# A change to a kernel

A Trainium2 kernel in raw Bass. Each change is traced through the code before it is run; then its result is given, and at the end why.

## The inputs

The reference program's inputs, by name, type and shape:

~~~text
L0_attn_x: float32 [4, 1024, 512]
L0_attn_Wq: float32 [512, 512]
L0_attn_Wk: float32 [512, 512]
L0_attn_Wv: float32 [512, 512]
L0_attn_Wo: float32 [512, 512]
L0_attn_rms_w: float32 [512]
L0_ffn_W_syn: float32 [2048, 512]
L0_ffn_b_syn: float32 [2048]
L0_ffn_W_out: float32 [512, 2048]
L0_ffn_b_out: float32 [512]
L0_ffn_gamma: float32 [512]
L0_ffn_beta: float32 [512]
~~~

## The kernel

This version passes the check below. Parts that the changes do not touch are left out, as marked.

~~~python
from contextlib import ExitStack
import concourse.bass as bass
from concourse import mybir
F32 = mybir.dt.float32
F16 = mybir.dt.float16
BF16 = mybir.dt.bfloat16
I32 = mybir.dt.int32
ALU = mybir.AluOpType
ACT = mybir.ActivationFunctionType
AX = mybir.AxisListType
P = 128
E = 512
H, DH = 16, 32
HG = H // 4
N = 2048
KB = E // P
NB = N // P
TOPK = max(1, int(N * (1.0 - 0.9)))
NT = 32
CHUNKS = 8
# ... lines 21 to 26 stand in the diff
AIM = 19.5
SEGS = 16
SEG = N // SEGS
# ... lines 30 to 33 left out
def build(nc, x, Wq, Wk, Wv, Wo, rms_w, W_syn, b_syn, W_out, b_out, gamma, beta,
          t_rot, t_dmask, t_qdec, t_kdec, t_rc, t_keep, t_ident, t_iota, out):
    ctx = ExitStack()
    with ctx:
        def sb(name, shape, dt):
            return ctx.enter_context(nc.sbuf_tensor(name, shape, dt))[:]
        def pb(name):
            return ctx.enter_context(nc.psum_tensor(name, [P, 512], F32))[:]
        def sem(name):
            return ctx.enter_context(nc.semaphore(name))
# ... lines 44 to 50 stand in the diff
        kdec = sb("kdec", [P, H], F32)
        rc = sb("rc", [P, CHUNKS, HG], F32)
        keep = sb("keep", [P, CHUNKS], F32)
        ident = sb("ident", [P, P], F32)
# ... lines 55 to 60 stand in the diff
        bet = sb("bet", [P, E], F32)
# ... lines 62 to 67 stand in the diff
        qkst = area2[:, 4096:6144].bitcast(F16).rearrange("p (m h c) -> p m h c", m=2, h=H)
        qk = area2[:, 0:2048].rearrange("p (r n) -> p r n", r=2)
        v = sb("v", [P, 2, E], F32)
        Pr = sb("Pr", [P, 2, 4, P], F32)
        unused = Pr.rearrange("p r j c -> p (r j c)").bitcast(F16)
        pair_c = sb("pair_c", [P, 2 * E], F32)
        qTd = pair_c[:, 0:E].rearrange("p (g c) -> p g c", g=HG)
# ... lines 75 to 77 left out
        xr = sb("xr", [P, RING, E], F32)
# ... lines 79 to 82 left out
        aT = pair_a[:, 0:E].rearrange("p (g c) -> p g c", g=HG)
# ... lines 84 to 89 left out
        cand = sb("cand", [P, 2, SEGS * 8], F32)
# ... lines 91 to 96 left out
        def col(name, n=1):
            k = names.setdefault(name, sum(m for m in widths.values()))
            widths.setdefault(name, n)
            return c[:, k:k + n]
        widths = {}
        mv, ve, r256, nm = col("mv", 2), col("ve"), col("r256"), col("nm")
        mvD, veD, rD = col("mvD", 2), col("veD"), col("rD")
        mrD = col("mrD")
        veR, rstdR = col("veR"), col("rstdR")
        mhalf, half = col("mhalf"), col("half")
        nt0, nt1, pre, nt2, t2 = (col(k) for k in ("nt0", "nt1", "pre", "nt2", "t2"))
        s1, s2, s3, rank, val, m8, fail, thr = (col(k) for k in ("s1", "s2", "s3", "rank", "val", "m8", "fail", "thr"))
        ndh, off, vq = col("ndh"), col("off"), col("vq")
# ... lines 110 to 121 stand in the diff
        syn_in = [woutT32[:, 0:N], woutT32[:, N:2 * N], area1[:, 0:N], area1[:, N:2 * N]]
        out_in = [area1[:, 3 * N:4 * N], area1[:, 3 * N:4 * N], syn_in[0], syn_in[1]]
        qkv_in = area2.rearrange("p (m b d) -> p m b d", m=3, b=KB)
        free_x, free_xn = (r[:, 3:5, :].rearrange("p a n -> p (a n)").bitcast(F16) for r in (xr, xn))
# ... lines 126 to 130 left out
        p_av, p_ffn, p_wo = pb("p_av"), pb("p_ffn"), pb("p_wo")
        SCORES = [1, 2, 0, 1]
        flips = {1: [sbank[1], sbank[2], p_av, p_ffn], 3: [sbank[1], sbank[2], p_av, p_ffn]}
        rowsums = {"syn": p_wo[:, 8:12], "out": p_wo[:, 16:20]}
        S = {k: sem(k) for k in (
            *(f"{w}_loaded{q}" for w in ("syn", "out") for q in range(4)), *(f"qkv_loaded{m}" for m in range(3)),
            "synT0", "synT2", "syn_flip", "syn_flat", *(f"outT{q}" for q in range(4)),
# ... lines 138 to 148 stand in the diff
            "ffn_done", "y_ready", "yst", "rD_ready", "yn_ready", "yg_ready", "out_ready", "out_stored", "seed", "passed")}
        block = ctx.enter_context(nc.Block())
# ... lines 151 to 155 left out
        def wait(eng, name, tile, per, n):
            value = tile.n * per + n
            if value <= 0:
                return
            eng.wait_ge(S[name], value)
        def apart(eng):
            eng.sem_inc(S["passed"], 1)
        def slot(ring, t):
            return ring[:, t.n % RING, :]
# ... lines 165 to 171 left out
        def _(sp):
# ... lines 173 to 176 left out
            def load(dst, src, name):
                sp.dma_start(dst, src).then_inc(S[name], 16)
            def load_x(n):
                load(xr[:, n, :], x[n * P:(n + 1) * P, :], f"x_loaded{n % 2}")
            def load_biases():
                load(rot, t_rot, "rot_loaded")
                load(boutx, rows(b_out, E), "b_loaded")
                load(bet, rows(beta, E), "b_loaded")
                load(bs16, b_syn.rearrange("(p a) -> p a", p=P), "b_loaded")
            def load_tables():
                load(gb, rows(b_syn, N), "rows_loaded")
                load(gam, rows(gamma, E), "rows_loaded")
                for dst, src in ((qdec, t_qdec), (kdec, t_kdec), (rc, t_rc), (keep, t_keep), (iota, t_iota)):
# ... lines 190 to 196 stand in the diff
                wait(sp, "z_done", a, 4, -4)
                sp.dma_start_transpose(xT[:, a.par], xhl.rearrange("p a n -> p (a n)")).then_inc(S["xT_ready"], 16)
            def qk_transposed(b):
                for m, name in enumerate(("qST", "kST")):
# ... lines 201 to 207 left out
            def prologue():
                load_x(0)
                load(ident, t_ident, "ident_loaded")
                for m, W in enumerate((Wq, Wk, Wv)):
                    load(qkv_in[:, m], W.rearrange("(b p) n -> p b n", p=P), f"qkv_loaded{m}")
# ... lines 213 to 216 left out
                x_transposed(Tile(0, 1))
# ... lines 218 to 226 stand in the diff
                sp.wait_ge(S["syn_sign"], 2)
                load(out_in[3], wt[:, 3, :], "out_loaded3")
# ... lines 229 to 231 left out
                sp.wait_ge(S["out_abs"], 1)
                load(out_in[1], wt[:, 1, :], "out_loaded1")
            def out_transpose(q, n):
                sp.wait_ge(S["out_tern"], n)
                sp.dma_start_transpose(woutT[:, :, q * P:(q + 1) * P], out_t[q]).then_inc(S[f"outT{q}"], 16)
            def step(sp, i, p):
# ... lines 238 to 256 left out
                if nxt and nxt.n >= 4:
                    wait(sp, "out_ready", nxt, 1, -RING + 1)
                    sp.dma_start(slot(xr, nxt), x[nxt.n * P:(nxt.n + 1) * P, :]).then_inc(S[f"x_loaded{nxt.par}"], 16)
# ... lines 260 to 270 left out
        def _(act):
            def sums(w, parts):
                for q in parts:
                    act.wait_ge(S[f"{w}_loaded{q}"], 16)
                    n = 4 * (w == "out") + q
                    if w == "out":
                        act.wait_ge(*(S["syn_flip"], 8) if q == 0 else (S["out_abs"], (2, 3, 1).index(q) + 1))
                    else:
                        act.wait_ge(*(S["qkv_abs"], 3) if q == 0 else (S["syn_abs"], q))
                    nc.scalar.activation(signs_b, (out_in if w == "out" else syn_in)[q], ACT.Abs,
                                         accum_out=pc[:, n:n + 1]).then_inc(S[f"{w}_abs"], 1)
            def sign(w, src, dst, thr):
                act.wait_ge(S[f"{w}_thr"], 1)
                nc.scalar.activation(dst, src, ACT.Sign, bias=thr, scale=BELOW).then_inc(S[f"{w}_sign"], 1)
            def qkv_sums(m):
# ... lines 286 to 288 left out
                nc.scalar.activation(signs_b, qkv_in[:, m].rearrange("p b d -> p (b d)"), ACT.Abs,
                                     accum_out=pc[:, 24 + m:25 + m]).then_inc(S["qkv_abs"], 1)
            def qkv_high(m):
# ... lines 292 to 297 stand in the diff
            def qkv_out(b, m):
                wait(act, "qkv_done", b, 3, m + 1)
                if m == 0:
                    wait(act, "kv_done", b, 1, -1)
                    wait(act, "vd_ready", b, 1, -1)
                dst = qk[:, b.par, m * E:(m + 1) * E] if m < 2 else v[:, b.par, :]
                nc.scalar.activation(dst, proj[(b.par + m) % 2], ACT.Copy,
                                     scale=QS / (WS * XS)).then_inc(S["qkv_out"], 1)
# ... lines 306 to 315 left out
            def qk_high(b):
                for m in range(2):
# ... lines 318 to 320 left out
                    nc.scalar.activation(qks[:, m, :, 0:2 + m:1 + m, :], src.unsqueeze(2).to_broadcast([P, H, 2, DH]),
                                         ACT.Copy).then_inc(S["qk_hi"], 1)
            def syn_flat(q):
                for g in range(4):
                    act.wait_ge(S["syn_flip"], 2 * q - 2 + g + 1)
                    nc.scalar.activation(wsynT[:, 4 * q + g].rearrange("p k t -> p (k t)"), flips[q][g],
                                         ACT.Copy).then_inc(S["syn_flat"], 1)
            def prologue():
# ... lines 329 to 344 left out
                qkv_out(first, 2)
# ... lines 346 to 351 stand in the diff
                sign("syn", syn_in[3], syn_other[3], syn_thr[1])
# ... lines 353 to 357 left out
            def step(act, i, p):
                a, b, t, u, d = (stage(i, p, k) for k in (2, 1, 0, -1, -2))
                tile0 = t and t.n == 0
# ... lines 361 to 367 stand in the diff
                                             ACT.Copy).then_inc(S["stateD_ready"], 1)
# ... lines 369 to 375 left out
                if u:
# ... lines 377 to 380 left out
                    nc.scalar.activation(hl[:, 0, :], masked, ACT.Copy).then_inc(S["hi_ready"], 1)
                if b and not (b.n < 3):
                    qkv_out(b, 0)
                if t:
                    if not tile0:
# ... lines 386 to 391 stand in the diff
                    wait(act, "nt_step", t, 5, 5)
                    nc.scalar.activation(unused, z[:, t.par, :], ACT.Sign, bias=nt2, scale=BELOW,
# ... lines 394 to 396 left out
                elif b:
# ... lines 398 to 400 left out
                if t and t.n == 1:
# ... lines 402 to 408 stand in the diff
                    wait(act, "yst", d, 4, 4)
                    nc.scalar.activation(y, y, ACT.Identity, scale=rD, bias=mrD).then_inc(S["yn_ready"], 1)
                if t:
# ... lines 412 to 418 stand in the diff
                if b:
                    qk_high(b)
                if tile0:
                    sign("out", out_in[2], signs_b, out_thr[1])
                    act.wait_ge(S["synT0"], 16)
                    sign("out", out_in[2], out_t[2], out_thr[0])
                    qkv_out(Tile(1, 0), 0)
                    act.wait_ge(S["out_tern"], 2)
                    sign("out", out_in[1], signs_b, out_thr[1])
                    qkv_out(Tile(1, 0), 1)
                    sign("out", out_in[1], out_t[1], out_thr[0])
# ... lines 430 to 432 left out
        def _(pool):
# ... lines 434 to 442 stand in the diff
                wait(pool, "xn_ready", a, 1, 1)
                wait(pool, "xh_ready", a, 1, 1)
                nc.gpsimd.tensor_tensor(xhl[:, 1, :], slot(xn, a), xhl[:, 0, :], ALU.subtract).then_inc(S["xl_ready"], 1)
            def biases(a):
                wait(pool, "xl_ready", a, 1, 1)
                nc.gpsimd.tensor_tensor(slot(xn, a), slot(xn, a), boutx, ALU.add).then_inc(S["xnb_ready"], 1)
                nc.gpsimd.tensor_tensor(slot(xr, a), slot(xr, a), bet, ALU.add).then_inc(S["beta_added"], 1)
            def rotary(b):
# ... lines 451 to 463 left out
                nc.gpsimd.tensor_tensor(q4[:, :, :, 0:8], q4[:, :, :, 0:8], r4, ALU.add).then_inc(S["rot_step"], 1)
            def qk_low(b):
                for m in range(2):
                    wait(pool, "qk_hi", b, 2, m + 1)
                    nc.gpsimd.tensor_tensor(qks[:, m, :, 2 - m, :],
                                            qk[:, b.par, m * E:(m + 1) * E].rearrange("p (h d) -> p h d", h=H),
                                            qks[:, m, :, 0, :], ALU.subtract).then_inc(S["qk_lo"], 1)
            def prologue():
# ... lines 472 to 484 left out
                pool.wait_ge(S["spread"], 1)
                nc.gpsimd.tensor_tensor(pc[:, 55:56], pc[:, 52:53], half, ALU.pow).then_inc(S["spread_root"], 1)
            def step(pool, i, p):
                a, b, t, u, d = (stage(i, p, k) for k in (2, 1, 0, -1, -2))
                if u:
                    wait(pool, "veR_ready", u, 1, 1)
                    nc.gpsimd.tensor_tensor(rstdR, veR, mhalf, ALU.pow).then_inc(S["rstdR_ready"], 1)
                if t:
                    wait(pool, "qkv_out", t, 3, 3)
                    wait(pool, "kv_done", t, 1, 0)
                    if t.n == 0:
                        pool.wait_ge(S["tables_loaded"], 5 * 16)
                    nc.gpsimd.tensor_tensor(vd.rearrange("p (h e) -> p h e", h=H),
                                            v[:, t.par, :].rearrange("p (h e) -> p h e", h=H),
                                            kdec.unsqueeze(2).to_broadcast([P, H, DH]), ALU.mult).then_inc(S["vd_ready"], 1)
                if t:
# ... lines 501 to 503 left out
                    nc.gpsimd.tensor_tensor(kvs.rearrange("p (g e) -> p g e", g=HG), state.rearrange("p (g e) -> p g e", g=HG),
                                            k.unsqueeze(2).to_broadcast([P, HG, DH]), ALU.mult).then_inc(S["kvs_ready"], 1)
# ... lines 506 to 508 left out
                if u and not (u.n >= NT - 2):
                    wait(pool, "hi_ready", u, 1, 1)
                    wait(pool, "loT", u, 16, 0)
# ... lines 512 to 517 stand in the diff
                    wait(pool, "yst", d, 4, 3)
                    nc.gpsimd.tensor_tensor(rD, veD, mhalf, ALU.pow).then_inc(S["rD_ready"], 1)
# ... lines 520 to 526 left out
                if t:
                    wait(pool, "sq_ready", t, 1, 1)
                    nc.gpsimd.tensor_tensor(sq[:, 0:2, :], sq[:, 0:2, :], sq[:, 2:4, :], ALU.add).then_inc(S["sq_sum"], 1)
                    wait(pool, "sq_sum", t, 2, 1)
                    nc.gpsimd.tensor_tensor(sq[:, 0, :], sq[:, 0, :], sq[:, 1, :], ALU.add).then_inc(S["sq_sum"], 1)
                if d:
                    wait(pool, "yg_ready", d, 1, 1)
                    wait(pool, "att_added", d, 1, 1)
                    wait(pool, "out_stored", d, 16, 0)
                    nc.gpsimd.tensor_tensor(o, y, slot(xr, d), ALU.add).then_inc(S["out_ready"], 1)
# ... lines 537 to 541 left out
        def _(pe):
            after = {(1, 0): ("qkv_out", 2), (1, 1): ("qkv_out", 3), (0, 3): ("qkv_out", 6), (0, 4): ("qkv_out", 5),
                     (1, 3): ("z_out", 4), (1, 4): ("z_out", 3)}
            def row_flipped(k):
# ... lines 546 to 554 stand in the diff
                                 stop=True).then_inc(S["row_all"], 1)
            def sums_spread(w):
                pe.wait_ge(S[f"{w}_abs"], 4)
                c0 = 0 if w == "syn" else 4
                nc.tensor.matmul(rowsums[w], ones, pc[:, c0:c0 + 4], start=True, stop=True).then_inc(S[f"{w}_sum"], 1)
            def syn_flipped(q):
                for g in range(4):
                    if q == 3:
                        pe.wait_ge(S["syn_flat"], g + 1)
                    for k in range(KB):
                        at = slice(g * E + k * P, g * E + (k + 1) * P)
                        for n, signs in enumerate((syn_other[q], syn_t[q])):
                            pe.wait_ge(S["syn_sign"], q - 1 + n + 1)
                            last = nc.tensor.matmul(flips[q][g][:, k * P:(k + 1) * P], signs[:, at], ident16,
                                                    start=n == 0, stop=n == 1)
                    last.then_inc(S["syn_flip"], 1)
            def projection(b, n, between=None):
# ... lines 572 to 580 left out
                if n < 3:
                    halves = ((0, 0), (1, 0), (0, 1)) if b.n == 0 else ((0, 0), (0, 1), (1, 0))
                    terms = [(k, l, w) for l, w in halves for k in range(KB)] if b.n == 0 else [
# ... lines 584 to 595 left out
                for m, (k, w) in enumerate(pairs):
# ... lines 597 to 600 left out
                    last = nc.tensor.matmul(bank, xT[:, b.par, k, :], w, start=m == 0, stop=m == len(pairs) - 1)
                last.then_inc(S["qkv_done" if n < 3 else "z_done"], 1)
            def q_transposed(t):
                wait(pe, "rot_step", t, 4, 4)
                wait(pe, "veR_ready", t, 1, 0)
                for g in range(HG):
                    last = nc.tensor.transpose(sbank[0][:, g * P:(g + 1) * P],
                                               qk[:, t.par, g * P:(g + 1) * P], ident)
                last.then_inc(S["qT_done"], 1)
# ... lines 610 to 616 stand in the diff
                row_spread(1)
                def third_row():
                    row_flipped(2)
                    row_spread(2)
                projection(first, 0, third_row)
                projection(first, 1)
                projection(first, 2)
                row_flipped(3)
# ... lines 625 to 630 stand in the diff
                pe.wait_ge(S["ident16_ready"], 1)
                syn_flipped(1)
# ... lines 633 to 636 left out
            def step(pe, i, p):
                b, t, u, d = (stage(i, p, k) for k in (1, 0, -1, -2))
                def scores(g):
# ... lines 640 to 649 left out
                    for j in range(4):
                        h = 4 * g + j
                        last = nc.tensor.matmul(sbank[SCORES[g]][:, j * P:(j + 1) * P], qkst[0:96, 1, h, :],
                                                qkst[0:96, 0, h, :], start=True, stop=True)
                    last.then_inc(S["scores_done"], 1)
                def values(g):
                    wait(pe, "P_ready", t, 4, g + 1)
                    for j in range(4):
                        h = 4 * g + j
                        last = nc.tensor.matmul(p_av[32 * j:32 * j + 32, g * P:(g + 1) * P],
                                                v[:, t.par, h * DH:(h + 1) * DH], Pr[:, g % 2, j, :],
                                                start=False, stop=g == HG - 1, skip_group_check=True)
                    last.then_inc(S["av_done"], 1)
                def failures():
                    wait(pe, "fail_ready", u, 1, 1)
# ... lines 665 to 671 stand in the diff
                    if d.n == 0:
                        for q in range(4):
                            pe.wait_ge(S[f"outT{q}"], 16)
                    for k in range(2 * NB):
# ... lines 676 to 679 left out
                        last = nc.tensor.matmul(p_ffn, hT[:, k, :], woutT[:, k % NB, :], start=k == 0,
                                                stop=k == 2 * NB - 1)
                    last.then_inc(S["ffn_done"], 1)
                if d and not (d.n >= NT - 2):
                    network(d, failures)
                elif u:
                    failures()
                if t and t.n > 1:
                    q_transposed(t)
# ... lines 689 to 694 stand in the diff
                    wait(pe, "qTd_ready", t, 1, 1)
                    wait(pe, "stateD_ready", t, 4, 4)
                    wait(pe, "sq_ready", t, 1, 0)
                    for g in range(HG):
                        last = nc.tensor.matmul(p_av[:, g * P:(g + 1) * P], stateD[:, g, :], qTd[:, g, :],
                                                start=g == 0, stop=False, skip_group_check=True)
                    last.then_inc(S["inter_done"], 1)
                    scores(0)
                    scores(1)
                    scores(2)
# ... lines 705 to 716 stand in the diff
                if t:
# ... lines 718 to 727 left out
                if t:
                    wait(pe, "vd_ready", t, 1, 1)
                    wait(pe, "P_ready", t, 4, 2)
                    for h in range(H):
                        g, j = h // 4, h % 4
                        last = nc.tensor.matmul(sbank[2][32 * j:32 * j + 32, g * DH:(g + 1) * DH],
                                                qk[:, t.par, E + h * DH:E + (h + 1) * DH],
                                                vd[:, h * DH:(h + 1) * DH], start=True, stop=True)
                    last.then_inc(S["kv_done"], 1)
# ... lines 737 to 740 left out
                if t:
                    wait(pe, "sq_sum", t, 2, 2)
                    wait(pe, "P_ready", t, 4, 3)
                    nc.tensor.matmul(sbank[0][:, 0:1], sq[:, 0, :], ones[:, 0:1], start=True, stop=True).then_inc(S["ss_done"], 1)
# ... lines 745 to 749 left out
        def _(dve):
            done = [0]
            def then(ins):
                done[0] += 1
                ins.then_inc(S["seed"], 1)
                dve.wait_ge(S["seed"], done[0])
            def pow2(dst, src):
                then(nc.vector.tensor_scalar(dst.bitcast(I32), src.bitcast(I32), 0x7F800000, None, ALU.bitwise_and))
            def ternary(w, src, dst, scratch, thr):
                then(nc.vector.tensor_scalar(scratch, src, thr[0], 2.0, ALU.is_gt, ALU.mult))
                then(nc.vector.tensor_scalar(dst, src, thr[1], 2.0, ALU.is_lt, ALU.mult))
                nc.vector.tensor_tensor(dst, scratch, dst, ALU.subtract).then_inc(S[f"{w}_tern"], 1)
            def ternary_of_signs(w, dst, other, n):
                dve.wait_ge(S[f"{w}_sign"], n)
# ... lines 764 to 770 stand in the diff
                bound, pow_, scale = pc[:, 27 + m:28 + m], pc[:, 33 + m:34 + m], pc[:, 36 + m:37 + m]
                then(nc.vector.tensor_scalar(bound, p_wo[:, m:m + 1], 1e-30, None, ALU.max))
                pow2(pow_, bound)
                then(nc.vector.reciprocal(scale, pow_))
                nc.vector.tensor_scalar(scale, scale, WS, None, ALU.mult).then_inc(S["qkv_scale"], 1)
            def qkv_weights():
                row_topped(0)
# ... lines 778 to 784 left out
                row_topped(2)
# ... lines 786 to 788 left out
                then(nc.vector.tensor_tensor(ppp, pc[:, 33:34], pc[:, 34:35], ALU.mult))
                then(nc.vector.tensor_tensor(ppp, ppp, pc[:, 35:36], ALU.mult))
# ... lines 791 to 796 stand in the diff
                nc.vector.scalar_tensor_tensor(wqkv[:, 1, :, m * E:(m + 1) * E], qkv_in[:, m], pc[:, 36 + m:37 + m],
                                               wqkv[:, 0, :, m * E:(m + 1) * E], ALU.mult,
                                               ALU.subtract).then_inc(S["qkv_wlo"], 1)
            def biases():
                dve.wait_ge(S["b_loaded"], 3 * 16)
                nc.vector.tensor_scalar(boutx, boutx, XS, None, ALU.mult).then_inc(S["bout_ready"], 1)
                then(nc.vector.tensor_reduce(pc[:, 40:41], bs16, AX.X, ALU.max))
                then(nc.vector.tensor_reduce(pc[:, 42:43], bs16, AX.X, ALU.min))
                then(nc.vector.tensor_scalar(pc[:, 42:43], pc[:, 42:43], -1.0, None, ALU.mult))
                nc.vector.tensor_tensor(pc[:, 40:41], pc[:, 40:41], pc[:, 42:43], ALU.max).then_inc(S["bsyn_max"], 1)
# ... lines 807 to 813 left out
            def syn_weights():
# ... lines 815 to 819 left out
                dve.wait_ge(S["row_all"], 4)
# ... lines 821 to 827 left out
            def row_stats(a):
                dve.wait_ge(S[f"x_loaded{a.par}"], a.half * 16 + 16)
                nc.vector.bn_stats(st6[:, 0, :], slot(xr, a)).then_inc(S["ln_stat"], 1)
# ... lines 831 to 833 left out
                nc.vector.tensor_scalar(ve, mv[:, 1:2], LN_EPS, 1.0 / (XS * XS), ALU.add, ALU.mult).then_inc(S["ln_stat"], 1)
# ... lines 835 to 837 left out
            def z_chunk(b, n):
# ... lines 839 to 841 left out
                nc.vector.scalar_tensor_tensor(z[:, b.par, n * 512:(n + 1) * 512], proj[(b.par + 3 + n) % 2], gs,
                                               gb[:, n * 512:(n + 1) * 512], ALU.mult, ALU.add).then_inc(S["z_out"], 1)
# ... lines 844 to 848 left out
            def prologue():
# ... lines 850 to 856 left out
                nc.vector.tensor_copy(ident16, ident).then_inc(S["ident16_ready"], 1)
# ... lines 858 to 861 left out
                for n in range(4):
                    z_chunk(first, n)
                    wait(dve, "z_out", first, 4, n + 1)
                    then(nc.vector.bn_stats(seed6[:, n, :], z[:, 0, n * 512:(n + 1) * 512]))
                then(nc.vector.bn_aggr(pc[:, 50:52], seed6))
                nc.vector.tensor_scalar(pc[:, 52:53], pc[:, 51:52], 1e-30, None, ALU.max).then_inc(S["spread"], 1)
                dve.wait_ge(S["spread_root"], 1)
                then(nc.vector.tensor_scalar(ndh, pc[:, 55:56], -0.5 / 359.4, None, ALU.mult))
                then(nc.vector.tensor_scalar(off, pc[:, 55:56], 0.5 / 359.4 * (N - 2 * (TOPK - AIM)), None, ALU.mult))
# ... lines 871 to 880 stand in the diff
                    wait(dve, "scores_done", t, 4, g + 1)
# ... lines 882 to 885 left out
                                                   ALU.mult, ALU.mult).then_inc(S["P_ready"], 1)
# ... lines 887 to 895 stand in the diff
                    for n in range(4 * k, 4 * k + 4):
                        nc.vector.max(cand[:, 0, 8 * n:8 * n + 8], masked[:, n * SEG:(n + 1) * SEG]).then_inc(S["seg_done"], 1)
                if u:
                    wait(dve, "kv_done", u, 1, 1)
# ... lines 900 to 902 left out
                    nc.vector.scalar_tensor_tensor(state, sbank[2][:, 0:P], kp, kvs, ALU.mult, ALU.add).then_inc(S["state_ready"], 1)
                    wait(dve, "ss_done", u, 1, 1)
                    nc.vector.tensor_scalar(veR, sbank[0][:, 0:1], 1.0 / E, LN_EPS, ALU.mult, ALU.add).then_inc(S["veR_ready"], 1)
                    wait(dve, "fail_all", u, 1, 1)
                    nc.vector.tensor_copy(failint[0:1, 0:1], p_wo[0:1, 0:1]).then_inc(S["fail_count"], 1)
                    wait(dve, "fail_count", u, 1, 1)
                    missed = dve.value_load(failint[0:1, 0:1])
                    with dve.If(missed > 0):
                        wait(dve, "seg_done", u, 16, 16)
                        nc.vector.tensor_copy(masked, z[:, u.par, :]).then_inc(S["general"], 1)
                        with dve.Fori(0, TOPK // 8) as r:
                            dve.wait_ge(S["general"], u.n * FB + r * 2 + 1)
                            apart(dve)
                            nc.vector.max(fb8, masked).then_inc(S["general"], 1)
                            dve.wait_ge(S["general"], u.n * FB + r * 2 + 2)
                            apart(dve)
                            nc.vector.match_replace(masked, fb8, masked, -BIG).then_inc(S["general"], 1)
                        dve.wait_ge(S["general"], u.n * FB + FB - 2)
                        apart(dve)
                        nc.vector.max(fb8, masked).then_inc(S["general"], 1)
# ... lines 923 to 927 left out
                    nc.vector.tensor_scalar(thr, val, 0.0, None, ALU.max).then_inc(S["thr_ready"], 1)
# ... lines 929 to 934 stand in the diff
                    nc.vector.scalar_tensor_tensor(masked, z[:, u.par, :], thr, z[:, u.par, :], ALU.is_ge,
# ... lines 936 to 940 left out
                if t:
                    wait(dve, "guess_ready", t, 1, 1)
                    nc.vector.tensor_scalar(pre, nt0, off, None, ALU.subtract).then_inc(S["nt_step"], 1)
                    wait(dve, "sum1", t, 1, 1)
                    wait(dve, "nt_step", t, 5, 1)
                    nc.vector.tensor_scalar(nt1, s1, ndh, pre, ALU.mult, ALU.add).then_inc(S["nt_step"], 1)
                if a:
                    row_shift(a)
                if u:
                    if u.n >= NT - 2:
                        wait(dve, "hi_ready", u, 1, 1)
                        wait(dve, "loT", u, 16, 0)
                        nc.vector.tensor_tensor(hl[:, 1, :], masked, hl[:, 0, :], ALU.subtract).then_inc(S["lo_ready"], 1)
                if d:
# ... lines 955 to 957 left out
                    if d.n == 0:
                        dve.wait_ge(S["out_tern"], 4)
# ... lines 960 to 965 stand in the diff
                    wait(dve, "sum2", t, 1, 1)
                    wait(dve, "nt_step", t, 5, 3)
                    nc.vector.tensor_scalar(nt2, s2, ndh, pre, ALU.mult, ALU.add).then_inc(S["nt_step"], 1)
                    wait(dve, "nt_step", t, 5, 4)
                    nc.vector.tensor_scalar(t2, nt2, -1.0, None, ALU.mult).then_inc(S["nt_step"], 1)
                if d:
# ... lines 972 to 974 left out
                    nc.vector.tensor_scalar(veD, mvD[:, 1:2], LN_EPS * XS * XS, None, ALU.add).then_inc(S["yst"], 1)
# ... lines 976 to 1014 left out
                if t:
                    wait(dve, "sum3", t, 1, 1)
                    nc.vector.tensor_scalar(rank, s3, -0.5, TOPK - N / 2, ALU.mult, ALU.add).then_inc(S["top_step"], 1)
# ... lines 1018 to 1020 left out
                    for r in range(RANKS // 8):
                        nc.vector.max(top[:, 8 * r:8 * r + 8], cand[:, r % 2, :]).then_inc(S["top_step"], 1)
# ... lines 1023 to 1034 left out
                    nc.vector.tensor_tensor(fail, pre, s1, ALU.max).then_inc(S["fail_ready"], 1)
# ... lines 1036 to 1092 left out
~~~

## The check

Each version is built for the chip and then run in the instruction-level simulator with its race detector on. The run must end, and the outputs must be finite and agree with the reference within bounds. A version can fail by a data race, a semaphore race, a deadlock, NaN or inf, wrong values, a read of memory that it has not written, or a refusal by the build. The simulator fills memory that was never written with NaN and refuses most reads of bytes that still belong to an earlier tile. The race detector takes semaphore waits and drains, with what follows from them, as order. Queue order serves between TensorE's matmuls and transposes, except in the row-tile case below; on another engine it does not order a compute instruction's write after an earlier compute instruction's read, whatever the distance. It also counts as data races, when nothing orders them, two engines on one PSUM bank and 32-partition quadrant, reads included; two matmuls from different row tiles of one tiling mode into one bank and quadrant; and two Pool instructions in which different Q7 cores both read or both write the same 16 partitions, the cores being counted from each operand's start partition. A wait on an engine's compute instruction covers its earlier compute instructions. Most reads of SBUF or PSUM bytes last written under another tensor's name are refused, padding included.

## Change 1, to the kernel above

~~~diff
--- before.py
+++ after.py
@@ -21,6 +21,7 @@
 RING = 5
 XS = 256.0
 WS = 2.0 ** 14
+AS = 256.0
 QS = 32.0
 LN_EPS = 1e-5
 RANKS = 32
@@ -44,7 +45,7 @@
         wqkv = sb("wqkv", [P, 2, KB, 3 * E], F16)
         wsynT = sb("wsynT", [P, NB, KB, P], F16)
         woutT = sb("woutT", [P, NB, E], F16)
-        wo = sb("wo", [P, KB, E], F32)
+        wo = sb("wo", [P, 2, KB, E], F16)
         rot = sb("rot", [P, CHUNKS, 3, 8], F32)
         dmask = sb("dmask", [P, H, P], F32)
         qdec = sb("qdec", [P, HG, P], F32)
@@ -55,6 +56,9 @@
         ident16 = sb("ident16", [P, P], F16)
         iota = sb("iota", [P, RANKS], F32)
         ones = sb("ones", [P, P], F32)
+        ones16 = sb("ones16", [P, P], BF16)
+        diag = sb("diag", [P, P], BF16)
+        ahl = sb("ahl", [P, 2, KB, P], F16)
         gb = sb("gb", [P, N], F32)
         boutx = sb("boutx", [P, E], F32)
         gam = sb("gam", [P, E], F32)
@@ -62,6 +66,7 @@
         area1 = sb("area1", [P, 4 * N], F32)
         z = area1[:, 0:2 * N].rearrange("p (r n) -> p r n", r=2)
         masked = area1[:, 2 * N:3 * N]
+        wo_in = masked.rearrange("p (b n) -> p b n", b=KB)
         hT = area1[:, 3 * N:4 * N].bitcast(F16).rearrange("p (b t) -> p b t", t=P)
         area2 = sb("area2", [P, 3 * KB * E], F32)
         qks = area2[:, 2048:4096].bitcast(F16).rearrange("p (m h a d) -> p m h a d", m=2, h=H, a=4)
@@ -110,12 +115,13 @@
         gs, so, ppp = col("gs"), col("so"), col("ppp")
         scale_syn, scale_out = col("scale_syn"), col("scale_out")
         fb8 = col("fb8", 8)
-        tops = col("tops", 4)
+        tops = col("tops", 5)
+        step_up, mant, att_factor, wo_back = col("step_up"), col("mant"), col("att_factor"), col("wo_back")
         failint = sb("failint", [P, 1], I32)
         pc = sb("pc", [P, 64], F32)
         rmsw = sb("rmsw", [P, KB], F32)
         syn_thr, out_thr = (pc[:, 21:22], pc[:, 22:23]), (pc[:, 46:47], pc[:, 47:48])
-        bs16 = sb("bs16", [P, N // P], F32)
+        bs16 = cand[:, 1, 0:N // P]
         halfrows = [m.bitcast(F16) for m in (pair_a, pair_b, pair_c)]
         signs_a, signs_b, _ = halfrows
         woutT32 = woutT.rearrange("p b n -> p (b n)").bitcast(F32)
@@ -138,11 +144,11 @@
             "ident_loaded", "ident16_ready", "rot_loaded", "b_loaded", "rows_loaded", "tables_loaded", "dmask_loaded", "wo_loaded", "constants", "stack_zero",
             "qkv_abs", "row_ready", "row_top", "row_all", "qkv_scale", "qkv_whi0", "qkv_whi1", "qkv_whi2", "qkv_wlo",
             "bsyn_max", "bout_ready", "syn_abs", "syn_sum", "syn_thr", "syn_sign", "syn_tern",
-            "out_abs", "out_sum", "out_thr", "out_sign", "out_tern", "wo_scaled", "spread", "spread_root",
+            "out_abs", "out_sum", "out_thr", "out_sign", "out_tern", "wo_scaled", "wo_abs", "wo_factor", "wo_high", "wo_low", "spread", "spread_root",
             "x_loaded0", "x_loaded1", "ln_stat", "r256_ready", "nm_ready", "xn_ready", "xh_ready", "xl_ready", "xT_ready",
             "qkv_done", "z_done", "qkv_out", "z_out", "rot_step", "vd_ready", "beta_added", "xnb_ready",
             "qT_done", "qTd_ready", "qk_hi", "qk_lo", "qST", "kST", "scores_done", "P_ready", "inter_done", "av_done",
-            "aT_ready", "sq_ready", "kv_done", "ss_done", "veR_ready", "rstdR_ready", "wo_done", "att_added",
+            "aT_ready", "factor_step", "diag_ready", "factors_spread", "an_ready", "ah_ready", "al_ready", "sq_ready", "kv_done", "ss_done", "veR_ready", "rstdR_ready", "wo_done", "att_added",
             "sq_sum", "kvs_ready", "stateD_ready", "state_ready",
             "guess_step", "guess_ready", "sum1", "sum2", "sum3", "nt_step", "w_out", "seg_done", "top_step",
             "fail_ready", "fail_all", "fail_count", "general", "thr_ready", "h_ready", "hi_ready", "lo_ready", "hiT", "loT",
@@ -190,7 +196,7 @@
                     load(dst, src, "tables_loaded")
             def load_wo():
                 load(rmsw, rms_w, "wo_loaded")
-                load(wo, Wo.rearrange("(b p) n -> p b n", p=P), "wo_loaded")
+                load(wo_in, Wo.rearrange("(b p) n -> p b n", p=P), "wo_loaded")
             def x_transposed(a):
                 wait(sp, "xh_ready", a, 1, 1)
                 wait(sp, "xl_ready", a, 1, 1)
@@ -218,9 +224,9 @@
                 sp.wait_ge(S["syn_loaded1"], 16)
                 load_tables()
                 sp.wait_ge(S["syn_loaded3"], 16)
+                load_wo()
                 load(out_in[0], wt[:, 0, :], "out_loaded0")
                 load(dmask, t_dmask, "dmask_loaded")
-                load_wo()
                 syn_transposed(0, 1)
                 load(out_in[2], wt[:, 2, :], "out_loaded2")
                 syn_transposed(2, 2)
@@ -292,6 +298,13 @@
                 act.wait_ge(S["qkv_scale"], m + 1)
                 nc.scalar.activation(wqkv[:, 0, :, m * E:(m + 1) * E], qkv_in[:, m], ACT.Copy,
                                      scale=pc[:, 36 + m:37 + m]).then_inc(S[f"qkv_whi{m}"], 1)
+            def wo_high():
+                act.wait_ge(S["wo_factor"], 1)
+                nc.scalar.activation(wo[:, 0], wo_in, ACT.Copy, scale=pc[:, 58:59]).then_inc(S["wo_high"], 1)
+            def attention_high(u):
+                wait(act, "an_ready", u, 1, 1)
+                wait(act, "wo_done", u, 1, 0)
+                nc.scalar.activation(ahl[:, 0], aT, ACT.Copy).then_inc(S["ah_ready"], 1)
             def load_syn(q):
                 act.dma_start(syn_in[q].rearrange("p (b d) -> p b d", d=E),
                               W_syn.rearrange("(b p) d -> p b d", p=P)[:, 4 * q:4 * q + 4, :]).then_inc(S[f"syn_loaded{q}"], 16)
@@ -346,6 +359,7 @@
                 sums("syn", (3,))
                 qkv_out(second, 0)
                 qkv_out(second, 1)
+                wo_high()
                 sign("syn", syn_in[1], syn_other[1], syn_thr[1])
                 qkv_out(second, 2)
                 sign("syn", syn_in[1], syn_t[1], syn_thr[0])
@@ -361,7 +375,7 @@
                 def heads_state():
                     wait(act, "state_ready", t, 1, 0)
                     if tile0:
-                        act.wait_ge(S["constants"], 5)
+                        act.wait_ge(S["constants"], 6)
                     for j in range(4):
                         head = slice(DH * j, DH * j + DH)
                         nc.scalar.activation(stateD[head, :, head], state[head, :].rearrange("p (g e) -> p g e", g=HG),
@@ -386,6 +400,8 @@
                         heads_state()
                     wait(act, "nt_step", t, 5, 2)
                     nc.scalar.activation(unused, z[:, t.par, :], ACT.Sign, bias=nt1, accum_out=s2).then_inc(S["sum2"], 1)
+                if u:
+                    attention_high(u)
                 if a:
                     normalised(a)
                 if t:
@@ -402,7 +418,7 @@
                     act.wait_ge(S["out_loaded0"], 32)
                     act.wait_ge(S["out_tern"], 3)
                     sign("out", out_in[0], signs_b, out_thr[1])
-                    act.wait_ge(S["wo_done"], 1)
+                    act.wait_ge(S["al_ready"], 1)
                     act.wait_ge(S["ss_done"], 1)
                     sign("out", out_in[0], out_t[0], out_thr[0])
                 if d:
@@ -412,7 +428,7 @@
                     wait(act, "av_done", t, 4, 4)
                     if t.n == 1:
                         act.wait_ge(S["outT0"], 16)
-                    wait(act, "wo_done", t, 1, 0)
+                    wait(act, "al_ready", t, 1, 0)
                     nc.scalar.activation(aT.rearrange("p g c -> p (g c)"), p_av, ACT.Copy).then_inc(S["aT_ready"], 1)
                     wait(act, "ss_done", t, 1, 0)
                     nc.scalar.activation(sq.rearrange("p g c -> p (g c)"), p_av, ACT.Square).then_inc(S["sq_ready"], 1)
@@ -434,9 +450,10 @@
             nc.gpsimd.memset(mhalf, -0.5).then_inc(S["constants"], 1)
             nc.gpsimd.memset(half, 0.5).then_inc(S["constants"], 1)
             nc.gpsimd.memset(ones, 1.0).then_inc(S["constants"], 1)
+            nc.gpsimd.memset(ones16, 1.0).then_inc(S["constants"], 1)
             nc.gpsimd.memset(state, 0.0).then_inc(S["constants"], 1)
             nc.gpsimd.memset(stateD.rearrange("p g c -> p (g c)"), 0.0).then_inc(S["constants"], 1)
-            pool.wait_ge(S["constants"], 5)
+            pool.wait_ge(S["constants"], 6)
             def power(dst, src, name):
                 nc.gpsimd.tensor_tensor(dst, src, mhalf, ALU.pow).then_inc(S[name], 1)
             def low_half(a):
@@ -512,6 +529,9 @@
                     if u.n == 0:
                         pool.wait_ge(S["outT1"], 16)
                     nc.gpsimd.tensor_tensor(hl[:, 1, :], masked, hl[:, 0, :], ALU.subtract).then_inc(S["lo_ready"], 1)
+                if u:
+                    wait(pool, "ah_ready", u, 1, 1)
+                    nc.gpsimd.tensor_tensor(ahl[:, 1], aT, ahl[:, 0], ALU.subtract).then_inc(S["al_ready"], 1)
                 if a:
                     low_half(a)
                 if d:
@@ -546,9 +566,10 @@
                 if k < 3:
                     pe.wait_ge(S["qkv_abs"], k + 1)
                 else:
-                    pe.wait_ge(S["bsyn_max"], 1)
-                c0 = 24 + k if k < 3 else 40
-                nc.tensor.transpose(p_ffn[0:1, k * P:(k + 1) * P], pc[:, c0:c0 + 1], ident).then_inc(S["row_ready"], 1)
+                    pe.wait_ge(*(S["bsyn_max"], 1) if k == 3 else (S["wo_abs"], 1))
+                c0 = 24 + k if k < 3 else (40, 57)[k - 3]
+                at = k % 4 * P
+                nc.tensor.transpose(p_ffn[0:1, at:at + P], pc[:, c0:c0 + 1], ident).then_inc(S["row_ready"], 1)
             def row_spread(k):
                 pe.wait_ge(S["row_top"], k + 1)
                 nc.tensor.matmul(p_wo[:, k:k + 1], ones[0:1, :], tops[0:1, k:k + 1], start=True,
@@ -610,7 +631,7 @@
             def prologue():
                 first, second = Tile(0, 0), Tile(0, 1)
                 pe.wait_ge(S["ident_loaded"], 16)
-                pe.wait_ge(S["constants"], 5)
+                pe.wait_ge(S["constants"], 6)
                 row_flipped(0)
                 row_spread(0)
                 row_flipped(1)
@@ -625,6 +646,8 @@
                 row_spread(3)
                 projection(second, 0)
                 projection(second, 1)
+                row_flipped(4)
+                row_spread(4)
                 projection(second, 2)
                 sums_spread("syn")
                 q_transposed(first)
@@ -665,7 +688,10 @@
                     if u.n == 0:
                         pe.wait_ge(S["out_thr"], 1)
                     wait(pe, "att_added", u, 1, 0)
-                    nc.tensor.matmul(p_wo[:, 0:1], ones, fail, start=True, stop=True).then_inc(S["fail_all"], 1)
+                    nc.tensor.matmul(p_wo[0:1, 0:1], fail, ones[:, 0:1], start=True, stop=True).then_inc(S["fail_all"], 1)
+                def factors_spread():
+                    wait(pe, "diag_ready", u, 1, 1)
+                    nc.tensor.matmul(p_wo[:, P:2 * P], ones16, diag, start=True, stop=True).then_inc(S["factors_spread"], 1)
                 def network(d, between=None):
                     wait(pe, "hiT", d, 16, 16)
                     wait(pe, "y_ready", d, 1, 0)
@@ -689,6 +715,10 @@
                 if b and b.n > 1:
                     for n in range(3):
                         projection(b, n)
+                        if n == 0:
+                            factors_spread()
+                elif u:
+                    factors_spread()
                 if t and t.n == 1:
                     q_transposed(t)
                 if t:
@@ -705,12 +735,14 @@
                 if u and u.n == NT - 1:
                     network(u)
                 if u:
-                    wait(pe, "aT_ready", u, 1, 1)
-                    wait(pe, "fail_count", u, 1, 1)
+                    wait(pe, "ah_ready", u, 1, 1)
                     if u.n == 0:
-                        pe.wait_ge(S["wo_scaled"], 1)
-                    for g in range(HG):
-                        last = nc.tensor.matmul(p_wo, aT[:, g, :], wo[:, g, :], start=g == 0, stop=g == HG - 1)
+                        pe.wait_ge(S["wo_low"], 1)
+                    terms = [(l, w, g) for l, w in ((0, 0), (0, 1), (1, 0)) for g in range(HG)]
+                    for m, (l, w, g) in enumerate(terms):
+                        if l and g == 0:
+                            wait(pe, "al_ready", u, 1, 1)
+                        last = nc.tensor.matmul(p_wo, ahl[:, l, g, :], wo[:, w, g, :], start=m == 0, stop=m == len(terms) - 1)
                     last.then_inc(S["wo_done"], 1)
                 if b:
                     projection(b, 3)
@@ -764,7 +796,8 @@
                 nc.vector.tensor_tensor(dst, dst, other, ALU.add).then_inc(S[f"{w}_tern"], 1)
             def row_topped(k):
                 dve.wait_ge(S["row_ready"], k + 1)
-                nc.vector.tensor_reduce(tops[0:1, k:k + 1], p_ffn[0:1, k * P:(k + 1) * P], AX.X,
+                at = k % 4 * P
+                nc.vector.tensor_reduce(tops[0:1, k:k + 1], p_ffn[0:1, at:at + P], AX.X,
                                         ALU.max).then_inc(S["row_top"], 1)
             def qkv_factor(m):
                 dve.wait_ge(S["row_all"], m + 1)
@@ -791,6 +824,22 @@
                 then(nc.vector.tensor_scalar(ppp, ppp, QS ** -3, None, ALU.mult))
                 biases()
                 row_topped(3)
+                wo_rows()
+            def wo_rows():
+                dve.wait_ge(S["wo_loaded"], 2 * 16)
+                for k in range(KB):
+                    last = nc.vector.tensor_scalar(wo_in[:, k, :], wo_in[:, k, :], rmsw[:, k:k + 1], None, ALU.mult)
+                last.then_inc(S["wo_scaled"], 1)
+                dve.wait_ge(S["wo_scaled"], 1)
+                nc.vector.reduce_sum(pc[:, 57:58], wo_in.rearrange("p b n -> p (b n)"), AX.X,
+                                     apply_absolute_value=True).then_inc(S["wo_abs"], 1)
+                row_topped(4)
+                dve.wait_ge(S["row_all"], 5)
+                then(nc.vector.tensor_scalar(pc[:, 59:60], p_wo[:, 4:5], 1e-30, None, ALU.max))
+                pow2(pc[:, 60:61], pc[:, 59:60])
+                then(nc.vector.reciprocal(pc[:, 58:59], pc[:, 60:61]))
+                then(nc.vector.tensor_scalar(wo_back, pc[:, 60:61], 1.0 / (AS * WS), None, ALU.mult))
+                nc.vector.tensor_scalar(pc[:, 58:59], pc[:, 58:59], WS, None, ALU.mult).then_inc(S["wo_factor"], 1)
             def qkv_low(m):
                 dve.wait_ge(S[f"qkv_whi{m}"], 1)
                 dve.wait_ge(S["qkv_scale"], m + 1)
@@ -871,10 +920,10 @@
                 then(nc.vector.tensor_scalar(pc[:, 56:57], pc[:, 50:51], -1.0, None, ALU.mult))
                 nc.vector.scalar_tensor_tensor(nt0, pc[:, 55:56], -1.2816, pc[:, 56:57], ALU.mult,
                                                ALU.add).then_inc(S["guess_ready"], 1)
-                dve.wait_ge(S["wo_loaded"], 2 * 16)
-                for k in range(KB):
-                    last = nc.vector.tensor_scalar(wo[:, k, :], wo[:, k, :], rmsw[:, k:k + 1], None, ALU.mult)
-                last.then_inc(S["wo_scaled"], 1)
+                dve.wait_ge(S["wo_high"], 1)
+                dve.wait_ge(S["wo_factor"], 1)
+                nc.vector.scalar_tensor_tensor(wo[:, 1], wo_in, pc[:, 58:59], wo[:, 0], ALU.mult,
+                                               ALU.subtract).then_inc(S["wo_low"], 1)
             def step(dve, i, p):
                 a, b, t, u, d = (stage(i, p, k) for k in (2, 1, 0, -1, -2))
                 def probs(g):
@@ -887,9 +936,24 @@
                 def attention_added(u):
                     wait(dve, "wo_done", u, 1, 1)
                     wait(dve, "beta_added", u, 1, 1)
+                    wait(dve, "factor_step", u, 3, 3)
+                    nc.vector.scalar_tensor_tensor(slot(xr, u), p_wo, att_factor, slot(xr, u), ALU.mult,
+                                                   ALU.add).then_inc(S["att_added"], 1)
+                def factors(u):
                     wait(dve, "rstdR_ready", u, 1, 1)
-                    nc.vector.scalar_tensor_tensor(slot(xr, u), p_wo, rstdR, slot(xr, u), ALU.mult,
-                                                   ALU.add).then_inc(S["att_added"], 1)
+                    nc.vector.tensor_scalar(step_up.bitcast(I32), rstdR.bitcast(I32), 0x7F800000, None,
+                                            ALU.bitwise_and).then_inc(S["factor_step"], 1)
+                    nc.vector.tensor_scalar(mant.bitcast(I32), rstdR.bitcast(I32), 0x007FFFFF, 0x3F800000, ALU.bitwise_and,
+                                            ALU.bitwise_or).then_inc(S["factor_step"], 1)
+                    wait(dve, "factor_step", u, 3, 1)
+                    nc.vector.tensor_scalar(diag, ident, step_up, None, ALU.mult).then_inc(S["diag_ready"], 1)
+                    wait(dve, "factor_step", u, 3, 2)
+                    nc.vector.tensor_scalar(att_factor, mant, wo_back, None, ALU.mult).then_inc(S["factor_step"], 1)
+                def attention_normalised(u):
+                    wait(dve, "factors_spread", u, 1, 1)
+                    wait(dve, "aT_ready", u, 1, 1)
+                    spread = p_wo[:, P:2 * P].unsqueeze(1).to_broadcast([P, HG, P])
+                    nc.vector.scalar_tensor_tensor(aT, spread, AS, aT, ALU.mult, ALU.mult).then_inc(S["an_ready"], 1)
                 def segments(k):
                     wait(dve, "w_out", t, 1, 1)
                     wait(dve, "top_step", t, 12, 0)
@@ -929,6 +993,7 @@
                     nc.vector.tensor_scalar(vq, val, -0.25, None, ALU.mult).then_inc(S["guess_step"], 1)
                     wait(dve, "guess_step", u, 1, 1)
                     nc.vector.scalar_tensor_tensor(nt0, nt0, 0.75, vq, ALU.mult, ALU.add).then_inc(S["guess_ready"], 1)
+                    factors(u)
                     if u.n == 0:
                         ternary_of_signs("out", out_t[1], signs_b, 4)
                     wait(dve, "thr_ready", u, 1, 1)
@@ -960,6 +1025,8 @@
                     nc.vector.scalar_tensor_tensor(y, p_ffn, so, slot(xn, d), ALU.mult, ALU.add).then_inc(S["y_ready"], 1)
                     wait(dve, "y_ready", d, 1, 1)
                     nc.vector.bn_stats(st6[:, 1, :], y).then_inc(S["yst"], 1)
+                if u:
+                    attention_normalised(u)
                 if t:
                     wait(dve, "nt_step", t, 5, 2)
                     nc.vector.tensor_scalar(pre, nt1, off, None, ALU.subtract).then_inc(S["nt_step"], 1)
~~~

### Trace

1. Diff, in order. Constant AS = 256. `wo` becomes [P,2,KB,E] F16 (8192 bytes, as before). New SBUF: `ones16` 256 B, `diag` 256 B, `ahl` 2048 B. `wo_in` is a view of `masked`. `tops` grows to 5 columns, with four new columns after it. `bs16` moves into `cand[:, 1, 0:16]`. Ten semaphores are added. SP: Wo goes to `wo_in`, and `load_wo` moves ahead of `out_in[0]`. ACT: `wo_high`, `attention_high`; the constants count becomes 6; two `wo_done` waits become `al_ready`. Pool: `ones16` memset and the subtract into `ahl[:, 1]`. PE: fifth `row_flipped`/`row_spread`, `factors_spread` into `p_wo[:, 128:256]`, `fail_all` to one element, 12 output matmuls. DVE: `wo_rows`, `wo_low`, `factors`, `attention_normalised`, and a new multiplier in `attention_added`.

2. Do the columns and space fit? The printed `col` calls summed to 47 columns before; now 48 + 4 = 52. The allocation of `c` is left out, and so is the SBUF total. SBUF growth is about 2.5 KiB, less the 64 bytes of `bs16`. Neither can be settled from printed lines.

3. Is the arithmetic right? `step_up` keeps the exponent of `rstdR`, a power of two, exact in BF16 on the diagonal. `ones16.T @ diag` puts the token's 2^e in every partition of its column, matching aT's [feature, g, token] layout. The product is aT·2^e·256 against Wo·2^14/pow, and it is undone by `mant * wo_back` with `wo_back` = pow/(AS·WS). One weight is at most the row bound, below 2·pow, so |wo| < 32768 in F16. A normalised activation is at most about 22.6·256 = 5793. Three of four hi/lo products are kept, so values close.

4. Can `masked` hold Wo? SP fills it after `syn_loaded3`. DVE scales it in place after `wo_loaded` 32 (both DMAs in full), and ACT reads it in `wo_high` after `wo_factor`. DVE's `wo_low` waits for `wo_high`. Guess-sum steps use `nt_step`, which DVE issues after `wo_low`; the first writer of `masked` in the loop is not printed. Within these lines the buffer is ordered. The aliases in lines 126 to 130 are unseen.

5. Does the fifth row deadlock? DVE order: `row_topped(3)`, `wo_rows`, `row_topped(4)`, wait `row_all` 5. PE order: row 3, `projection(second, 0)`, `projection(second, 1)`, `row_flipped(4)`, `row_spread(4)`. PE needs `wo_abs`, which DVE issues before it blocks, and then `row_top` 5. The low weights must already precede `row_topped(3)`: PE runs all three first-tile projections before `row_flipped(3)`, and those use w = 1. Where DVE issues the second tile's row statistics is left out (lines 850 to 856); if that were after `qkv_weights`, a cycle would exist, but no printed line says so. ACT's `wo_high` comes after `qkv_out(second, 1)`, which PE's `projection(second, 1)` already satisfies.

6. `p_ffn[0:1, 0:128]` is reused for k = 4. The old reader was `row_topped(0)`; PE has since waited `row_top` 4 in `row_spread(3)`, and that covers it. Later, `syn_flipped(1)` writes `p_ffn` only after PE waited `row_top` 5. Both sides are held by `pe.wait_ge(S["row_top"], k + 1)`.

7. Now `p_wo` in the prologue. `row_spread(4)` writes `p_wo[:, 4:5]`; its predecessors were read by DVE before `row_top` 5, except column 3, which `syn_weights` reads later. DVE then does `dve.wait_ge(S["row_all"], 5)` and reads `p_wo[:, 4:5]` in the tensor_scalar with ALU.max. What is PE's next write to that bank? The printed order is `row_spread(4)`, `projection(second, 2)`, `sums_spread("syn")`. The last writes `rowsums["syn"]`, `p_wo[:, 8:12]`, all four quadrants, the same bank. Does it wait for the DVE read?

8. `sums_spread("syn")` has one wait: `pe.wait_ge(S["syn_abs"], 4)`. Those four increments come from ACT's `sums("syn", ...)`, each waiting on a load, on earlier `syn_abs` counts or, at q = 0, on `qkv_abs` 3. In ACT's order `sums("syn", (3,))` stands before `qkv_out(second, 0)`, `qkv_out(second, 1)` and only then `wo_high()`, the first ACT instruction known to wait on `wo_factor`. So `syn_abs` 4 carries nothing of DVE's read.

9. Could `projection(second, 2)` carry it? Its waits lie in omitted lines 572 to 580 and 584 to 600. Its bank is `proj[(1 + 2) % 2]` = proj[1], last read by `qkv_out(second, 0)`, count 4, again issued by ACT before `wo_high()`. Its xT was already used by `projection(second, 0)`, and all three low weights were finished for the first tile. The `after` table has no entry (1, 2). Its bank, activations and weights thus give no reason for a wait on `wo_factor` or DVE's `seed` count.

10. So DVE's read of column 4 and PE's write of columns 8 to 11 are unordered. The Trainium skill's PSUM page says collisions are by bank and quadrant, not address, so disjoint columns do not help. The old column 3 read differed: it lies in `syn_weights` behind omitted lines, where a prior `syn_sum` wait would order it. Qkv column reads are followed by `row_topped` of a later row before PE's next write; column 4 has no such successor.

11. Loop use of `p_wo`. `fail_all` waits `att_added` of the previous tile; DVE reads the element before `diag_ready`, so `factors_spread` follows that read. `an_ready` follows DVE's read of the spread, `ah_ready` follows that, and PE's first output matmul waits `ah_ready`; the removed `fail_count` wait is implied. `attention_normalised` has one PSUM input and one SBUF input, which is legal.

12. `aT` and `ahl`: ACT's high half waits `an_ready` and the previous `wo_done`; Pool's low half waits `ah_ready`; ACT's next `aT` write and the tile-0 sign reusing that room wait `al_ready`. Pool reads only SBUF. PE waits `ah_ready`, and `al_ready` before l = 1. For u = 0, `wo_low` covers both halves of `wo`.

13. Loop progress: DVE issues `factors` before `attention_normalised`, and PE issues `factors_spread` after `projection(b, 0)` or alone when no b > 1 exists. For b.n = 2, u.n = 0; on the last trip only u remains and the `elif` serves. ACT places `attention_high` after sum2, whose `nt_step` 2 DVE issues earlier. No printed cycle appears.

14. `bs16` in `cand[:, 1]` is loaded before `b_loaded` 48 and used up in the prologue; candidate writes come with the first tile's segments. It stays under the tensor's own name.

15. Weighing: the unordered pair of steps 7 to 10 exists on every run in the sense of the detector, whatever the timing. The unseen column count and row-statistics order are only possibilities. The forecast is a data race on bank `p_wo` between DVE's read of `p_wo[:, 4:5]` and the syn sums matmul.

Verdict before the run: it fails with a data race (chance of passing: 27 in 100).

### Result

The version failed with a data race.

~~~text
PsumBankConflict: PSUM bank conflict (core 0): DVE READ(p_wo) and the earlier PE WRITE(p_wo) both use PSUM bank 7, partitions 0-31, and nothing orders them: the earlier instruction is PE instruction #83 and engine DVE is only synchronized with PE instructions through #70.
Prior Instruction I-3730 :  PE Matmult wait:S[syn_abs]>=4 out=[dt.float32@p_wo_set+8:[[512, 128], [1, 4]]] in=[dt.float32@pc_set:[[64, 128], [1, 4]], dt.float32@ones_set:[[128, 128], [1, 128]]] start_tensor_calc=True stop_tensor_calc=True tile_size=(128, 128) tile_position=(0, 0)  update:S[syn_sum]++1
Current Instruction I-10659 : DVE TensorScalarPtr wait:S[row_all]>=5 out=[dt.float32@pc_set+59:[[64, 128], [1, 1]]] in=[dt.float32@p_wo_set+4:[[512, 128], [1, 1]], 0.000000000000000000000000000001] op0=AluOpType.max reverse0=False op1=AluOpType.bypass reverse1=False apply_transpose=False is_tensor_scalar_addr=False is_scalar_tensor_tensor=False is_tensor_tensor_scan=False negate_second_output=False  update:S[seed]++1
~~~

## Trying a fix

Step 7 asks the question and steps 8 to 10 find this fault. I-3730 is `sums_spread("syn")`, PE #83, waiting only for `syn_abs` 4; I-10659 is the DVE read of column 4 behind `row_all` 5, known only through PE #70. PE must wait for `wo_factor`, which DVE increments after that read.

~~~diff
--- before.py
+++ after.py
@@ -650,4 +650,5 @@
                 row_spread(4)
                 projection(second, 2)
+                pe.wait_ge(S["wo_factor"], 1)
                 sums_spread("syn")
                 q_transposed(first)
~~~

The `wo_factor` increment follows DVE's read of column 4, so the syn sums matmul is ordered after that read. Before that increment DVE needs only `row_all` 5, which PE's earlier `row_spread(4)` supplies, so no cycle arises. The column 3 read likely follows a `syn_sum` wait, as before the change. No space or count changes. The remaining risk is a later fault in the rebuilt loop or at an omitted alias of `masked`, which the first report would hide. Chance of passing: 82 in 100.

The patched version passed the check.

The run confirms that the added wait orders the pair and that the program ends; the patched version was not run on a chip. The patch cures the fault. "PE must wait for `wo_factor`" is too strong: the read's own `seed` increment would serve, and a wait for `wo_factor` also covers four later DVE instructions that the fault does not involve. "DVE needs only `row_all` 5" omits `wo_loaded` and `row_ready` 5, both already met before `row_spread(4)`. The column 3 order was a guess at left-out lines.

## Why change 1 failed

Two engines on one PSUM bank and quadrant must be ordered, reads included; the check and the Trainium skill's PSUM page both say so. Before the change there was no column 4 read to protect, and the column 3 read likely waited for the syn sums. A chip may be harmed: that page says a TensorE write meeting a VectorE read raises `PSUM_COLLISION` and the read mostly returns wrong data. Whether the two meet in time was not run.

The trace in hindsight. The forecast was right, and steps 7 to 10 decided it. One side remark is false: step 13, "on the last trip only u remains". When u is tile 31, stage -2 still holds d as tile 30; the `elif u` branch serves all the same. Step 12's label "tile-0 sign" is wrong too: the sign that waits for `al_ready` stands under `if t and t.n == 1`, so it runs in tile 1's trip, while the order stated there holds. Step 9 partly rests on omitted waits, step 10's remark on the qkv columns on omitted calls of `qkv_factor`, and step 5 on omitted row statistics. The patched version passed, which settles the doubts about space and about that cycle, since the repair changes neither.

To carry over. When a change adds a read of a PSUM bank that other results share, find the nearest accesses by other engines, before and after it, reads included, anywhere in that bank and quadrant, and name the wait that orders each with the new read; disjoint columns give no protection.
